# A change to a kernel

A Trainium2 kernel in raw Bass. Each change is traced through the code before it is run; then its result is given, and at the end why.

## The inputs

The reference program's inputs, by name, type and shape:

~~~text
x: float32 [4, 256, 256]
cond_2048: float32 [4, 256]
L0_cond_W_emb: float32 [256, 512]
L0_cond_b_emb: float32 [512]
L0_cond_g_norm: float32 [256]
L0_cond_W_qkv: float32 [256, 768]
L0_cond_g_q: float32 [16]
L0_cond_g_k: float32 [16]
L0_cond_W_out: float32 [256, 256]
L0_attn_W_qkv: float32 [256, 768]
L0_attn_W_out: float32 [256, 256]
L0_attn_b_out: float32 [256]
L0_ffn_w_gate: float32 [256, 1024]
L0_ffn_w_up: float32 [256, 1024]
L0_ffn_w_down: float32 [1024, 256]
L1_cond_W_ih: float32 [256, 768]
L1_cond_W_hh: float32 [256, 768]
L1_cond_b_ih: float32 [768]
L1_cond_b_hh: float32 [768]
L1_attn_w_qkv: float32 [256, 768]
L1_attn_w_o: float32 [256, 256]
L1_cond2_rms_weight: float32 [256]
L1_cond2_Wk: float32 [256, 256]
L1_cond2_Wo: float32 [256, 256]
L1_cond2_ln_gamma: float32 [256]
L1_cond2_ln_beta: float32 [256]
L1_ffn_Wr: float32 [256, 1]
L1_ffn_br: float32 [1]
L1_ffn_W1: float32 [256, 1024]
L1_ffn_b1: float32 [1024]
L1_ffn_W2: float32 [1024, 256]
L1_ffn_b2: float32 [256]
~~~

## The kernel

This version passes the check below. Parts that the changes do not touch are left out, as marked.

~~~python
from contextlib import ExitStack
import numpy as np
import concourse.bass as bass
from concourse import mybir
ALU = mybir.AluOpType
ACT = mybir.ActivationFunctionType
AX = mybir.AxisListType
F32 = mybir.dt.float32
BF16 = mybir.dt.bfloat16
I32 = mybir.dt.int32
P = 128
B, S, D = 4, 256, 256
NH, HD = 16, 16
# ... lines 14 to 19 left out
HC = NH * 32 // P
# ... lines 21 to 32 left out
def shape_constants():
# ... lines 34 to 43 left out
    inv = (np.float32(1.0) / np.float32(10000.0) ** (np.arange(0, HD, 2, dtype=np.float32) / np.float32(HD))).astype(np.float32)
    for t in range(ST):
        ang = ((t * P + p).astype(np.float32)[:, None] * inv[None, :]).astype(np.float32)
# ... lines 47 to 52 left out
def build(nc, d, out):
    ctx = ExitStack()
    with ctx:
        def sb(name, shape, dt=F32):
            return ctx.enter_context(nc.sbuf_tensor(name, shape, dt))
        def psum(name, shape=(P, 512), dt=F32):
            return ctx.enter_context(nc.psum_tensor(name, list(shape), dt))
        def sem(name):
            return ctx.enter_context(nc.semaphore(name))
# ... lines 62 to 68 left out
        shared = sb("shared", [P, 4 * HC * S])
        w_kt = shared[:, 0:KC * FF].rearrange("p (c n) -> p c n", c=KC)
        w_down = shared[:, KC * FF:].rearrange("p (c n) -> p c n", c=FC)
# ... lines 72 to 96 left out
        grids = sb("grids", [P, 4 * B * S])
        grid, x0, wt0, wt1 = (grids[:, B * S * n:B * S * (n + 1)].rearrange("p (b s) -> p b s", b=B) for n in range(4))
        work = sb("work", [P, 6144])
        npair = work[:, 4096:5248]
        g_row = [a.rearrange("p (u g n) -> p u g n", u=32, g=2) for a in (big_flat[:, 0:4096], grids[:, :])]
        def part(at, *shape):
# ... lines 103 to 105 left out
            return work[:, at:at + n].rearrange(f"p ({lhs}) -> p {lhs}", **dict(zip(names, shape)))
# ... lines 107 to 115 left out
        qT = sb("qT", [P, HC, S])
# ... lines 117 to 121 left out
        prob = [work[:, 3072 + 512 * k:3584 + 512 * k] for k in range(4)] + [probs_b[:, k, :] for k in range(4)]
        oq = part(5120, NH // 4, S)
        rinv = sb("rinv", [P, ST, NH])
        o_sb = sb("o_sb", [P, ST, D])
        sums = sb("sums", [P, NT])
        rstd = sb("rstd", [P, NT])
        adaA = sb("adaA", [P, KC, B])
        adaB = sb("adaB", [P, KC, B])
        banks8 = psum("banks8", (P, 8 * 512))
        bank = [banks8[:, 512 * k:512 * (k + 1)] for k in range(8)]
        pS, pT, pO, pM = bank[0:2], bank[2:4], bank[4], bank[5:8]
        ident = cst[:, C_ID:C_ID + P]
        amax = sb("amax", [P, B * ST, 3])
        amax3 = sb("amax3", [P, 3])
        gmax = sb("gmax", [P, 3])
        scl = sb("scl", [P, 3])
        inv = sb("inv", [P, 3])
        sscale = sb("sscale", [P, 1])
        ident16 = sb("ident16", [P, P], BF16)
        as16 = lambda a: a.bitcast(BF16)
# ... lines 142 to 149 stand in the diff
        kTs = [shared[:, 1024 * n:1024 * (n + 1)].rearrange("p (g s) -> p g s", g=HC) for n in range(2)]
        qTs = [qT, shared[:, 2048:3072].rearrange("p (g s) -> p g s", g=HC)]
        qRs = [shared[:, 3072 + S * n:3072 + S * (n + 1)] for n in range(2)]
        quads = [work[:, 3072:5120], probs_b[:, :, :].rearrange("p a b -> p (a b)")]
        quad_s = banks8[:, 0:2048]
        pR, pX, pY = pM
        big_end = big_flat[:, 5120:6144]
        c_qkp = [qkp, shared[:, 0:KC * FF].rearrange("p (t h e) -> p t h e", t=ST, e=32)]
        c_vs = [v_sb, big_end.rearrange("p (t h e) -> p t h e", t=ST, e=VW)]
        c_kT = [grids[:, 1024 * n:1024 * (n + 1)].rearrange("p (g s) -> p g s", g=HC) for n in range(2)]
        c_qT = [qT, grids[:, 2048:3072].rearrange("p (g s) -> p g s", g=HC)]
        c_qR = [grids[:, 3072 + S * n:3072 + S * (n + 1)] for n in range(2)]
        c_p = [work[:, 1536 * n:1536 * (n + 1)].rearrange("p (j x) -> p j x", j=4) for n in range(2)]
        raw = part(3072, ST, 2 * D)
        turned = part(4096, ST, 2 * D)
        quad_c = quad_s.rearrange("p (j x) -> p j x", j=4)
        zero8 = sb("zero8", [P, ST, 4])
# ... lines 167 to 171 left out
        hid, sgm, kept = (work[:, FF * n:FF * (n + 1)] for n in range(3))
# ... lines 173 to 183 left out
        pre_n = sb("pre_n", [P, 16])
        nzh = sb("nzh", [P, 24])
        ld_x = sem("ld_x")
        ld_c = sem("ld_c")
        ld_w1 = sem("ld_w1")
        ld_g = sem("ld_g")
        rd_pe, rd_act, rd_dve, rd_pool = sem("rd_pe"), sem("rd_act"), sem("rd_dve"), sem("rd_pool")
        dve_step, act_step, pool_step = sem("dve_step"), sem("act_step"), sem("pool_step")
        zero_ok = sem("zero_ok")
        s_sums, s_rstd, s_xr, s_ada, s_adat = sem("s_sums"), sem("s_rstd"), sem("s_xr"), sem("s_ada"), sem("s_adat")
        s_xt, s_xtc = sem("s_xt"), sem("s_xtc")
        s_ms = sem("s_ms")
        (a_s, a_max, a_r, a_re, a_k, a_exp, a_v, a_oqc, a_ot, a_on, a_otc, a_qkv, a_qkvc, a_sq, a_ms, a_qkn, a_t, a_t0c, a_tq1c, a_tk1c,
         a_q2, a_q2x, a_q2c, a_w, a_wotc, a_wpc, a_root, a_rq) = (sem("a_" + n) for n in (
            "s max r re k exp v oqc ot on otc qkv qkvc sq ms qkn t t0c tq1c tk1c q2 q2x q2c w wotc wpc root rq").split())
        (c_s, c_m, c_r, c_re, c_k, c_e, c_v, c_oqc, c_ot, c_on, c_otc, c_pj, c_x, c_qkv, c_qc, c_vc, c_rot, c_t, c_tc, c_td) = (sem("c_" + n) for n in (
            "s m r re k e v oqc ot on otc pj x qkv qc vc rot t tc td").split())
# ... lines 201 to 208 stand in the diff
        ld_hh, ld_w3, ld_f, g_zero, g_zero5 = sem("ld_hh"), sem("ld_w3"), sem("ld_f"), sem("g_zero"), sem("g_zero5")
        g_h, g_hist, g_rm, g_nm, g_zm, g_tr, g_tn, g_tz, g_sr, g_sz, g_th, g_pn, g_zh, g_gi, g_ni, g_gd, g_nd, g_act, g_g2, g_sdr, g_sdn, g_sdz, g_open, g_row0 = (sem("g_" + n) for n in (
            "h hist rm nm zm tr tn tz sr sz th pn zh gi ni gd nd act g2 sdr sdn sdz open row0").split())
        (f_wtc, f_ks, f_x3, f_x3b, f_kr, f_aexp, f_yT, f_rs8, f_lnn, f_fxc, f_wexp, f_gelu, f_pe, f_dve) = (sem("f_" + n) for n in (
            "wtc ks x3 x3b kr aexp yT rs8 lnn fxc wexp gelu pe dve").split())
        in_order = (("wt", 2), ("keys", 1), ("x3", 4), ("srow", 1), ("attb", 1), ("proj", 1), ("y", 4), ("dot", 1), ("lb", 1), ("wrow", 1), ("fx", 1), ("selT", 1),
                    ("h1", 2), ("twc", 1), ("ol", 1), ("sc", 4))
        before = {n: sum(c for _, c in in_order[:k]) for k, (n, _) in enumerate(in_order)}
        def from_pe(name, n):
            return before[name] + n
        of_dve = (("kms", 1), ("score", 1), ("sh", 1), ("att", 1), ("attd", 1), ("projc", 1), ("yd", 4), ("var", 1), ("nm", 1), ("dg", 1), ("sel", 1), ("wsh", 1), ("tw", 1),
                  ("selTc", 1), ("xw", 1), ("out", 4))
        dve_before = {n: sum(c for _, c in of_dve[:k]) for k, (n, _) in enumerate(of_dve)}
        def from_dve(name, n):
            return dve_before[name] + n
        brT = sb("brT", [P, KC, B * NBLK])
        rowv = sb("rowv", [P, 7, D])
# ... lines 226 to 241 left out
        selT = work[:, 2048:2048 + S]
        kscr, xw = (work[:, 4096 + D * n:4096 + D * (n + 1)] for n in (1, 2))
# ... lines 244 to 261 left out
        def keep_warm(n, bank):
            for _ in range(n):
                nc.tensor.matmul(bank[:, :], zero16[:, 0:P], zero16[:, :], start=True, stop=True, skip_group_check=True)
# ... lines 265 to 273 left out
        def phase1_pe(pe):
# ... lines 275 to 279 left out
            def v_in(b):
                for t in range(ST):
                    for k in range(KC):
                        mm = nc.tensor.matmul(pR[:, t * D:(t + 1) * D], xnT[:, k, b * S + t * P:b * S + (t + 1) * P], w_qkv1[:, k, 2 * D:3 * D],
                                              start=(k == 0), stop=(k == KC - 1), skip_group_check=True)
                mm.then_inc(a_qkv, 1)
            def heads_in(b, side, half):
                pe.wait_ge(a_qkn, 2 * b + 2)
                if half == 0:
# ... lines 289 to 292 left out
                    if b >= 2:
                        pe.wait_ge((a_q2x, a_q2c)[side], (b - 1, 2 * b - 3)[side])
                elif b == 0 and side == 0:
                    pe.wait_ge(a_qkvc, 3)
                out = pR if half else (pX, pY)[side]
                for c in range(2):
                    for t in range(ST):
                        h0 = side * NH + 4 * (2 * half + c)
# ... lines 301 to 303 left out
            def scores(b, g):
# ... lines 305 to 314 left out
                for t in range(ST):
                    for j in range(4):
                        r = slice(32 * j, 32 * j + 32)
                        mm = nc.tensor.matmul(bank[j][:, t * S:(t + 1) * S], qTs[b % 2][r, g, t * P:(t + 1) * P], kTs[b % 2][r, g, :],
                                              start=True, stop=True, skip_group_check=True)
                mm.then_inc(a_s, 1)
            def rows_again(b, g):
# ... lines 322 to 334 left out
                for t in range(ST):
                    mm = nc.tensor.transpose(pR[:, t * P:(t + 1) * P], qkps[b % 2][:, t, 4 * g:4 * g + 4, :].rearrange("p h e -> p (h e)"), ident)
                mm.then_inc(a_r, 1)
            def by_key(b, g):
                G = 4 * b + g
                pe.wait_ge(a_re, G + 1)
                for t in range(ST):
                    for j in range(4):
                        r = slice(32 * j, 32 * j + 32)
                        mm = nc.tensor.matmul(bank[j][:, t * S:(t + 1) * S], kTs[b % 2][r, g, t * P:(t + 1) * P], qRs[G % 2][r, :],
                                              start=True, stop=True, skip_group_check=True)
                mm.then_inc(a_k, 1)
# ... lines 347 to 367 left out
            def out_cols(b):
                pe.wait_ge(a_on, b + 1)
                for c in range(KC):
                    for t in range(ST):
                        mm = nc.tensor.transpose(pR[:, c * S + t * P:c * S + (t + 1) * P], o_sb[:, t, c * P:(c + 1) * P], ident)
# ... lines 373 to 381 left out
            def second_v(b):
                for t in range(ST):
                    for k in range(KC):
                        mm = nc.tensor.matmul(pR[:, t * D:(t + 1) * D], oT[:, k, t * P:(t + 1) * P], w_qkv2[:, k, 2 * D:3 * D],
                                              start=(k == 0), stop=(k == KC - 1), skip_group_check=True)
                mm.then_inc(a_q2, 1)
            def fused_weights(m):
# ... lines 389 to 391 left out
                if m == 1:
                    for n in range(KC):
                        for k in range(KC):
                            mm = nc.tensor.matmul(pR[:, n * D:(n + 1) * D], oT[:, k, n * P:(n + 1) * P], w_qkv2[:, k, 2 * D:3 * D],
# ... lines 396 to 400 left out
            for k in range(KC):
                for m in range(KC):
                    mm = nc.tensor.transpose(bank[3][:, k * D + m * P:k * D + (m + 1) * P], w_out1[:, m, k * P:(k + 1) * P], ident)
            mm.then_inc(a_w, 1)
            keep_warm(6, bank[0])
            for side in range(2):
                heads_in(0, side, 0)
            for b in range(B):
# ... lines 409 to 454 left out
                if b + 1 < B:
                    for side in range(2):
                        heads_in(b + 1, side, 0)
# ... lines 458 to 471 left out
        def phase1_act(act):
            def qk_out(b, t):
# ... lines 474 to 476 left out
                nc.scalar.copy(tmp[:, t, :], (pX, pY)[t][:, :]).then_inc(a_qkvc, 1)
            def v_out(b):
                act.wait_ge(a_qkv, 3 * b + 3)
                nc.scalar.copy(vs[b % 2][:, :, :, 0:HD], pR[:, :].rearrange("p (t h e) -> p t h e", t=ST, e=HD)).then_inc(a_qkvc, 1)
            def out_of_groups(b, n):
                act.wait_ge(a_v, 4 * b + 2 * n + 2)
                nc.scalar.copy(oq[:, 2 * n:2 * n + 2, :].rearrange("p g s -> p (g s)"), pO[:, :]).then_inc(a_oqc, 1)
            def out_cols_out(b):
                act.wait_ge(a_ot, 3 * b + 3)
                nc.scalar.copy(oT[:, :, :].rearrange("p a b -> p (a b)"), pR[:, :]).then_inc(a_otc, 1)
            def second_out(b):
                act.wait_ge(a_q2, 3 * b + 2)
                nc.scalar.copy(big[:, ST * b + 1, 0:2 * D], pY[:, :]).then_inc(a_q2c, 1)
            def second_v_out(b):
                act.wait_ge(a_q2, 3 * b + 3)
                nc.scalar.copy(big[:, ST * b:ST * b + ST, 2 * D:3 * D], pR[:, :].rearrange("p (a b) -> p a b", a=ST)).then_inc(a_q2c, 1)
# ... lines 493 to 503 left out
            nc.scalar.copy(oT[:, :, :].rearrange("p a b -> p (a b)"), bank[3][:, :]).then_inc(a_wotc, 1)
            for b in range(B):
                for g in range(4):
                    if g == 0:
                        act.wait_ge(a_t, 4 * b + 3)
                        nc.scalar.activation(qTs[b % 2][:, 2:4, :].rearrange("p a b -> p (a b)"), pR[:, :], ACT.Identity, scale=g_col[:, 0:1]).then_inc(a_tq1c, 1)
# ... lines 510 to 524 left out
                    act.wait_ge(a_k, 4 * b + g + 1)
# ... lines 526 to 533 left out
        def phase1_pool(pool):
# ... lines 535 to 549 left out
                for dst, idx, w in ((gmats[b], x0, wt0), (gm1, ix1, wt1)):
                    for k in range(KC):
                        a = nc.gpsimd.tensor_scalar(dst[:, k, :], idx[:, b, :], cst[:, C_PART + k:C_PART + k + 1], None, ALU.is_equal)
                    ch.done(a)
                    for k in range(KC):
                        a = nc.gpsimd.tensor_tensor(dst[:, k, :], dst[:, k, :], w[:, b, :], ALU.mult)
                    ch.done(a)
                nc.gpsimd.tensor_tensor(gmats[b], gmats[b], gm1, ALU.add).then_inc(e_gm, 1)
                pool.wait_ge(e_gm, b + 1)
            pool.wait_ge(a_qkvc, 2)
            pool.wait_ge(a_rq, 1)
            rows_of(0, 1)
            pool.wait_ge(e_grid, 1)
            for b in range(B):
                resampling(b)
                if b + 1 < B:
                    normalised(b + 1)
            pool.wait_ge(a_qkn, 2 * B)
# ... lines 568 to 580 stand in the diff
            chain = Chain(v, dve_step, n0)
            def mean_squares(b, tiles):
                for t in tiles:
                    v.wait_ge(a_sq, 2 * b + t + 1)
                    a = nc.vector.tensor_reduce(ssq[:, t, :], sq[:, t, :].rearrange("p (h e) -> p h e", e=HD), AX.X, ALU.add)
                    chain.done(a)
                if ST - 1 in tiles:
                    nc.vector.tensor_scalar(nrm[:, :, :], ssq[:, :, :], 1.0 / HD, 1e-6, ALU.mult, ALU.add).then_inc(a_ms, 1)
            def heads_out(b):
                v.wait_ge(a_t, 4 * b + 1)
                nc.vector.tensor_scalar(qTs[b % 2][:, 0:2, :].rearrange("p a b -> p (a b)"), pX[:, :], g_col[:, 0:1], None, ALU.mult).then_inc(a_t0c, 1)
                v.wait_ge(a_t, 4 * b + 2)
                nc.vector.tensor_copy(kTs[b % 2][:, 0:2, :].rearrange("p a b -> p (a b)"), pY[:, :]).then_inc(a_t0c, 1)
            def late_keys(b):
                v.wait_ge(a_t, 4 * b + 4)
                nc.vector.tensor_copy(kTs[b % 2][:, 2:4, :].rearrange("p a b -> p (a b)"), pR[:, :]).then_inc(a_tk1c, 1)
            def out_normalised(b):
                v.wait_ge(a_ot, 3 * b + 2)
# ... lines 599 to 628 left out
            heads_out(0)
            for b in range(B):
                for g in range(4):
# ... lines 632 to 635 left out
                    if G == 3:
# ... lines 637 to 639 left out
                        nc.vector.tensor_tensor(w_qkv2[:, :, 2 * D:3 * D], w_qkv2[:, :, 2 * D:3 * D], pR[:, :].rearrange("p (m n) -> p m n", m=KC), ALU.add).then_inc(a_wpc, 1)
                    v.wait_ge(a_r, G + 1)
                    nc.vector.tensor_scalar(qRs[G % 2], pR[:, 0:S], g_col[:, 0:1], None, ALU.mult).then_inc(a_re, 1)
                    if g == 0:
                        late_keys(b)
# ... lines 645 to 656 left out
                    elif b + 1 < B:
                        heads_out(b + 1)
# ... lines 659 to 663 left out
            largest_of(NT - 2, slice(0, 2))
            v.wait_ge(a_q2c, 2 * B - 1)
            largest_of(NT - 1, slice(0, 2))
            v.wait_ge(a_q2c, 2 * B)
            for t in range(NT - 2, NT):
                largest_of(t, slice(2, 3))
            v.sem_inc(rd_dve, 4)
            phase2_dve(v, chain.n0 + chain.n)
        LEAD, Q = 8, 4 * B
        def phase2_pe(pe):
            def heads_in(b, side):
                pe.wait_ge(p_qk, b + 1)
                if side and b:
                    pe.wait_ge(p_tc, 2 * b + 1)
                elif b >= 3:
                    pe.wait_ge(e_xgc, b - 2)
                out = pR if side and b == 0 else pX
                for g in range(4):
                    for t in range(ST):
                        h0 = side * NH + 4 * g
                        mm = nc.tensor.transpose(out.bitcast(BF16)[:, g * S + t * P:g * S + (t + 1) * P],
                                                 qkp16s[b % 2][:, t, h0:h0 + 4, :].rearrange("p h e -> p (h e)"), ident16[:, :])
                mm.then_inc(p_t, 1)
# ... lines 687 to 700 stand in the diff
                b, g = divmod(G, 4)
                pe.wait_ge(p_split, G + 1)
                if G:
                    pe.wait_ge(a_re, Q + G)
                for t in range(ST):
                    mm = nc.tensor.transpose(pY.bitcast(BF16)[:, t * P:(t + 1) * P], qkp16s[b % 2][:, t, 4 * g:4 * g + 4, :].rearrange("p h e -> p (h e)"),
                                             ident16[:, :])
                mm.then_inc(a_r, 1)
            def by_key(H):
# ... lines 710 to 722 stand in the diff
                b, g = divmod(G, 4)
                pe.wait_ge(a_exp, Q + 4 * G + 4)
                if g == 0:
                    pe.wait_ge(p_v8, b + 1)
                if g % 2 == 0 and G:
                    pe.wait_ge(a_oqc, 2 * B + G // 2)
                for t in range(ST):
                    for j in range(4):
                        mm = nc.tensor.matmul(pR[32 * j:32 * j + 32, (g % 2) * S:(g % 2 + 1) * S], vs[b % 2][:, t, 4 * g + j, :],
                                              prob[(4 * G + j) % 8][:, t * S:(t + 1) * S], start=(t == 0), stop=(t == ST - 1), skip_group_check=True)
                mm.then_inc(a_v, 1)
            def out_rows(b, t):
                if t == 0:
# ... lines 736 to 741 stand in the diff
                    pe.wait_ge(a_on, B + 2 * b + 1)
                out = bank[0] if t and b == B - 1 else pX
                for g in range(4):
                    mm = nc.tensor.transpose(out[:, g * P:(g + 1) * P], oq[:, g, t * P:(t + 1) * P], ident)
                mm.then_inc(a_ot, 1)
            def out_cols(b):
                pe.wait_ge(a_on, B + 2 * b + 2)
                for c in range(KC):
                    for t in range(ST):
                        mm = nc.tensor.transpose(pX[:, c * S + t * P:c * S + (t + 1) * P], o_sb[:, t, c * P:(c + 1) * P], ident)
                mm.then_inc(a_ot, 1)
            def resample(b, out):
                pe.wait_ge(e_gm, b + 1)
                pe.wait_ge(p_x, b + 1)
                for m in range(KC):
                    for k in range(KC):
                        mm = nc.tensor.matmul(out[:, m * S:(m + 1) * S], gmats[b][:, k, m * P:(m + 1) * P], xT[:, k, b * S:(b + 1) * S],
                                              start=(k == 0), stop=(k == KC - 1), skip_group_check=True)
                mm.then_inc(e_xg, 1)
            def projected(b):
# ... lines 762 to 766 left out
                mm.then_inc(p_proj, 1)
# ... lines 768 to 772 left out
            pe.wait_ge(p_inv, 1)
            for side in range(2):
                heads_in(0, side)
# ... lines 776 to 790 left out
                if b >= 1 and h == 7:
                    out_cols(b - 1)
                if b >= 1 and h == 9:
                    projected(b - 1)
                if b >= 1 and h == 12:
                    resample(b - 1, pX)
            values(4 * B - 1)
            keep_warm(3, bank[1])
            for t in range(ST):
                out_rows(B - 1, t)
            keep_warm(3, bank[1])
            out_cols(B - 1)
            projected(B - 1)
            keep_warm(6, bank[1])
            resample(B - 1, pY)
            pe.wait_ge(e_xg, B)
            pe.sem_inc(rd_pe, 4)
            phase3_pe(pe)
# ... lines 809 to 815 stand in the diff
                    act.wait_ge(a_ot, 3 * B + 3 * (b - 1) + 2)
                nc.scalar.copy(oq[:, 2 * n:2 * n + 2, :].rearrange("p g s -> p (g s)"), pR[:, :]).then_inc(a_oqc, 1)
            def regather(b, src):
                act.wait_ge(e_xg, b + 1)
                nc.scalar.copy(xg[:, :, :, TILE * b:TILE * (b + 1)].rearrange("p t m u -> p m t u"),
                               src[:, :].rearrange("p (m t u) -> p m t u", m=KC, t=TILES)).then_inc(e_xgc, 1)
            def out_cols_out(b):
                act.wait_ge(a_ot, 3 * B + 3 * b + 3)
                nc.scalar.copy(oT[:, :, :].rearrange("p a b -> p (a b)"), pX[:, :]).then_inc(a_otc, 1)
            def scaled(b, qs, done):
                for q in qs:
                    a = nc.scalar.activation(of_batch(b, q, q + 1), of_batch(b, q, q + 1), ACT.Identity, scale=inv[:, q:q + 1])
                a.then_inc(done, 1)
            act.wait_ge(p_inv, 1)
            for b in range(1, 3):
# ... lines 831 to 837 stand in the diff
            for H in range(B * NH):
                b, h = divmod(H, NH)
                act.wait_ge(a_k, Q + H + 1)
                if H >= 8:
                    act.wait_ge(a_v, Q + H // 4 - 1)
                nc.scalar.activation(prob[H % 8], bank[3 + H % 2], ACT.Exp, scale=sscale[:, 0:1]).then_inc(a_exp, 1)
                if b + 1 < B and h in (0, 2):
                    heads_out(b + 1, h // 2)
                if b >= 1 and h == 1:
                    out_of_groups(b - 1, 1)
                if h == 9:
                    out_of_groups(b, 0)
                if b >= 1 and h == 7:
                    out_cols_out(b - 1)
                if b >= 1 and h == 12:
                    regather(b - 1, pX)
            out_of_groups(B - 1, 1)
            out_cols_out(B - 1)
# ... lines 856 to 864 left out
        def phase2_pool(pool):
            ch = Chain(pool, pool_step, 1)
            def pushed(b, q0, q1):
                pool.wait_ge((p_e, p_ev)[q0 == 2], b + 1)
# ... lines 869 to 871 left out
            def rounded_qk(b):
                if b >= 2:
                    pool.wait_ge(a_r, Q + 4 * b - 4)
                    ch.done(nc.gpsimd.memset(qkp16s[b % 2][:, :, 0:NH, HD:HD + 3], 0.0))
                for t in range(ST):
                    a = nc.gpsimd.tensor_tensor(qkp16s[b % 2][:, t, :, 0:HD], of_batch(b, 0, 2)[:, t, :].rearrange("p (h e) -> p h e", e=HD),
                                                exps(b, 0, 2)[:, t, :].rearrange("p (h e) -> p h e", e=HD), ALU.subtract)
                a.then_inc(p_qk, 1)
            def rounded_v(b):
                if b >= 2:
                    pool.wait_ge(a_v, Q + 4 * b - 4)
                for t in range(ST):
                    a = nc.gpsimd.tensor_tensor(vs[b % 2][:, t, :, 0:HD], of_batch(b, 2, 3)[:, t, :].rearrange("p (h e) -> p h e", e=HD),
                                                exps(b, 2, 3)[:, t, :].rearrange("p (h e) -> p h e", e=HD), ALU.subtract)
                a.then_inc(p_v8, 1)
            def split(G):
                b, g = divmod(G, 4)
                h = slice(4 * g, 4 * g + 4)
                part_of = lambda n: qkp16s[b % 2][:, :, h, HD + n]
                pool.wait_ge(a_max, Q + 4 * G + 4)
                ch.done(nc.gpsimd.tensor_tensor(part_of(0), nraw[:, :, h], zero8[:, :, :], ALU.add))
# ... lines 893 to 898 stand in the diff
                split(4 * b)
                if b == 0:
                    pushed(0, 2, 3)
                    rounded_v(0)
                if b + 1 < B:
                    pushed(b + 1, 2, 3)
                split(4 * b + 1)
                if b + 1 < B:
                    rounded_v(b + 1)
                split(4 * b + 2)
                if b + 2 < B:
                    pushed(b + 2, 0, 2)
                split(4 * b + 3)
                if b + 2 < B:
                    rounded_qk(b + 2)
            pool.wait_ge(p_v8, B)
            pool.wait_ge(p_qk, B)
            for a in g_row:
                nc.gpsimd.memset(a[:, :, :, :], 0.0).then_inc(g_row0, 1)
            pool.wait_ge(p_split, 4 * B)
            pool.sem_inc(rd_pool, 4)
            phase3_pool(pool, ch.n0 + ch.n)
        def phase2_dve(v, n1):
            chain = Chain(v, dve_step, n1)
            v.wait_ge(e_gm, B)
            def exponents(b, q0, q1, done):
                e, y = exps(b, q0, q1), of_batch(b, q0, q1)
                if b >= 2:
                    v.wait_ge((p_qk, p_v8)[q0 == 2], b - 1)
                chain.done(nc.vector.tensor_scalar(e.bitcast(I32), y.bitcast(I32), EXP_BITS, None, ALU.bitwise_and))
                return nc.vector.tensor_scalar(e, e, 2.0 ** -6, 1.5 * 2.0 ** 20, ALU.max, ALU.mult).then_inc(done, 1)
            def top(H):
                b, h = divmod(H, NH)
                v.wait_ge(a_s, Q + H + 1)
# ... lines 933 to 938 stand in the diff
                    v.wait_ge(a_k, Q + 4 * G - 4)
                nc.vector.tensor_copy(qR16s[G % 2], pY.bitcast(BF16)[:, 0:S]).then_inc(a_re, 1)
            def out_normalised(b, t):
                v.wait_ge(a_ot, 3 * B + 3 * b + t + 1)
                x = (bank[0] if t and b == B - 1 else pX)[:, :].rearrange("p (h e) -> p h e", e=32)
                chain.done(nc.vector.reciprocal(rinv[:, t, :], x[:, :, HD]))
                if b and t == 0:
                    v.wait_ge(a_ot, 3 * B + 3 * b)
                nc.vector.scalar_tensor_tensor(o_sb[:, t, :].rearrange("p (h e) -> p h e", e=HD), x[:, :, 0:HD], scl[:, 2:3], bcast_heads(rinv[:, t, :]),
                                               ALU.mult, ALU.mult).then_inc(a_on, 1)
            def projected_out(b):
                v.wait_ge(p_proj, b + 1)
                for c in range(KC):
                    a = nc.vector.scalar_tensor_tensor(xT[:, c, b * S:(b + 1) * S], pX[:, c * S:(c + 1) * S], b_out2[:, c:c + 1],
                                                       xT[:, c, b * S:(b + 1) * S], ALU.add, ALU.add)
                a.then_inc(p_x, 1)
            nc.vector.tensor_reduce(amax3[:, :], amax[:, :, :].rearrange("p t g -> p g t"), AX.X, ALU.max).then_inc(s_am, 1)
            v.wait_ge(s_gmax, 1)
            chain.done(nc.vector.tensor_reduce(gmax[0:3, 0:1], pX[0:3, 0:P], AX.X, ALU.max))
            nc.vector.tensor_copy(tw[0:3, :], gmax[0:3, 0:1].broadcast_to([3, P])).then_inc(s_am, 1)
            v.wait_ge(s_gmax, 2)
            chain.done(nc.vector.tensor_scalar(scl[:, :], pX[:, S:S + 3], 1.0 / FP8_MAX, None, ALU.mult))
            nc.vector.reciprocal(inv[:, :], scl[:, :]).then_inc(p_inv, 1)
            chain.done(nc.vector.scalar_tensor_tensor(sscale[:, :], scl[:, 0:1], float(HD) ** -0.5, scl[:, 1:2], ALU.mult, ALU.mult))
            v.wait_ge(p_inv, 1)
            for q in range(2):
                a = nc.vector.tensor_scalar(of_batch(0, q, q + 1), of_batch(0, q, q + 1), inv[:, q:q + 1], None, ALU.mult)
            chain.done(a)
# ... lines 967 to 981 stand in the diff
                    top(H + LEAD)
                if H % 4 == 2 and 0 <= H + 2 < B * NH:
                    rows_out((H + 2) // 4)
                if H in (-6, -3):
                    v.wait_ge(p_yv, (H + 6) // 3 + 1)
                    exponents((H + 6) // 3, 2, 3, p_ev)
                if b >= 0 and b + 2 < B and h == 2:
                    v.wait_ge(p_y, b + 2)
                    exponents(b + 2, 0, 2, p_e)
# ... lines 991 to 996 stand in the diff
                    projected_out(b - 1)
            for t in range(ST):
                out_normalised(B - 1, t)
            projected_out(B - 1)
            v.wait_ge(p_x, B)
            v.sem_inc(rd_dve, 4)
            phase3_dve(v, chain.n0 + chain.n)
        bank_r, bank_n, bank_z = pS[0], pS[1], pT[0]
        bank_a, bank_b, bank_c, bank_d, bank_x = pT[1], pO, pM[0], pM[1], pM[2]
        zr, zz, signs = bank_x[:, 0:16], bank_x[:, 16:208], bank_x[:, 208:210]
        def h_at(t):
            return 24 * (0 if t == 0 else 1 + (t - 1) % RING)
        def h_col(t, c):
            return h_ring[:, h_at(t):h_at(t) + 24].rearrange("p (b x) -> p b x", b=B)[:, :, 3 * c + 2]
        def blocks(a, e, w=2):
            return a.rearrange("p (r m x) -> p m r x", r=32, m=KC, x=w)[:, :, :, e]
        def every(a, e, w=2):
# ... lines 1014 to 1021 left out
        def phase3_pe(pe):
            def hidden_in(tile, n, up, ks=range(KC)):
# ... lines 1024 to 1032 left out
                bank = ((bank_d, bank_b), (bank_c, bank_a))[n][up]
                for k in ks:
                    mm = nc.tensor.matmul(bank[:, :], xg[:, tile, k, :], w_gate[:, k, n * 512:(n + 1) * 512] if not up else w_up[2 * k + n],
# ... lines 1036 to 1078 left out
            def gate(t, bank, g, seed, done):
                pe.wait_ge(seed, t + 1)
                for c in range(KC):
                    for j in range(4):
                        mm = nc.tensor.matmul(bank[32 * j:32 * j + B, 0:64], h_col(t, c),
# ... lines 1084 to 1103 left out
            for bank in (bank_r, bank_n, bank_z):
                mm = nc.tensor.matmul(bank[:, 0:64], zero16[:, 0:P], zero16[:, 0:64], start=True, stop=True, skip_group_check=True)
# ... lines 1106 to 1129 left out
        def phase3_act(act):
# ... lines 1131 to 1135 left out
            def gate_copy(tile, n):
                nc.scalar.copy(hid[:, 512 * n:512 * (n + 1)], (bank_d, bank_c)[n][:, :]).then_inc(e_gc, 1)
            def up_copy(tile, n):
# ... lines 1139 to 1141 left out
                nc.scalar.copy(kept[:, 512 * n:512 * (n + 1)], (bank_b, bank_a)[n][:, :]).then_inc(e_uc, 1)
            def by_hidden_out(tile, n):
# ... lines 1144 to 1146 left out
                nc.scalar.copy(keptT[:, 4 * n:4 * n + 4, :].rearrange("p c s -> p (c s)"), (bank_c, bank_d)[n][:, :]).then_inc(e_trc, 1)
# ... lines 1148 to 1154 left out
            def seed(bank, rows, done):
                return nc.scalar.copy(bank[:, 0:64], rows).then_inc(done, 1)
# ... lines 1157 to 1367 left out
        AT = (slice(0, P), slice(P, 3 * P))
# ... lines 1369 to 1378 left out
        def phase5_pe(pe):
# ... lines 1380 to 1397 left out
            def head_tile(out, b, side, half, t):
                for c in range(2):
                    h0 = side * NH + 4 * (2 * half + c)
                    mm = nc.tensor.transpose(out[:, c * S + t * P:c * S + (t + 1) * P], c_qkp[b % 2][:, t, h0:h0 + 4, :].rearrange("p h e -> p (h e)"), ident)
                return mm
            def heads_in(b, side, half):
                if half == 0 and side == 0:
# ... lines 1405 to 1411 left out
                elif side == 0:
# ... lines 1413 to 1418 left out
                for t in range(ST):
                    mm = head_tile((pX, pY)[side], b, side, half, t)
                mm.then_inc(c_t, 1)
            def scores(G):
# ... lines 1423 to 1428 left out
                for n in range(2):
                    if G:
                        pe.wait_ge(c_e, 2 * G - 1 + n)
                    for j in (2 * n, 2 * n + 1):
                        for t in range(ST):
                            nc.tensor.matmul(bank[j][:, AT[t].stop - P:AT[t].stop], ident16[:, :], later16[:, :], start=(t == 0), stop=False, skip_group_check=True)
                for t in range(ST):
                    for j in range(4):
                        r = slice(32 * j, 32 * j + 32)
                        mm = nc.tensor.matmul(bank[j][:, AT[t]], c_qT[b % 2][r, g, t * P:(t + 1) * P], c_kT[b % 2][r, g, 0:P * (t + 1)],
                                              start=False, stop=True, skip_group_check=True)
                mm.then_inc(c_s, 1)
            def rows_again(G):
# ... lines 1442 to 1446 left out
                for n, t in enumerate((1, 0)):
                    pe.wait_ge(c_m, 2 * G + n + 1)
                    mm = nc.tensor.transpose(pR[:, t * P:(t + 1) * P], c_qkp[b % 2][:, t, 4 * g:4 * g + 4, :].rearrange("p h e -> p (h e)"), ident)
                mm.then_inc(c_r, 1)
            def by_key(G):
                b, g = divmod(G, 4)
                for t in range(ST):
                    for j in range(4):
                        nc.tensor.matmul(bank[j][:, AT[t].stop - P:AT[t].stop], later16[:, :], ident16[:, :], start=(t == 0), stop=False, skip_group_check=True)
                pe.wait_ge(c_re, G + 1)
                for t in range(ST):
                    for k in range(t + 1):
                        for j in range(4):
                            r = slice(32 * j, 32 * j + 32)
                            o = AT[t].start + k * P
                            mm = nc.tensor.matmul(bank[j][:, o:o + P], c_kT[b % 2][r, g, k * P:(k + 1) * P], c_qR[G % 2][r, t * P:(t + 1) * P],
# ... lines 1463 to 1490 left out
            def out_cols(b):
                pe.wait_ge(c_on, 2 * b + 2)
                for c in range(KC):
                    for t in range(ST):
                        mm = nc.tensor.transpose((pX if b + 1 < B else pR)[:, c * S + t * P:c * S + (t + 1) * P], o_sb[:, t, c * P:(c + 1) * P], ident)
# ... lines 1496 to 1511 left out
            for n, w in enumerate((wk, wo)):
                for hc in range(KC):
                    for kc in range(KC):
                        mm = nc.tensor.transpose(bank[n][:, hc * D + kc * P:hc * D + (kc + 1) * P], w[:, kc, hc * P:(hc + 1) * P], ident)
                mm.then_inc(f_pe, 1)
            keep_warm(6, bank[2])
            pe.wait_ge(c_vc, 1)
            for t in range(ST):
                pe.wait_ge(c_rot, t + 1)
                if t:
# ... lines 1522 to 1525 left out
                    head_tile(pR, 0, 0, 1, 1).then_inc(c_t, 1)
                    head_tile(pO, 0, 1, 1, 1).then_inc(c_t, 1)
                else:
                    head_tile(pR, 0, 0, 1, 0)
                    head_tile(pO, 0, 1, 1, 0)
                    keep_warm(6, bank[2])
            keep_warm(3, bank[2])
# ... lines 1533 to 1562 left out
            keep_warm(3, bank[0])
            for t in range(ST):
                out_rows(B - 1, t)
            keep_warm(4, bank[0])
            out_cols(B - 1)
            keep_warm(3, bank[0])
# ... lines 1569 to 1572 left out
        def phase5_act(act):
            def qk_out(b, t):
# ... lines 1575 to 1577 left out
                nc.scalar.copy(raw[:, t, :], (pX, pY)[t][:, :]).then_inc(c_qc, 1)
            def v_out(b):
# ... lines 1580 to 1582 left out
                nc.scalar.copy(c_vs[b % 2][:, :, :, 0:HD], (pY if b else pO)[:, :].rearrange("p (t h e) -> p t h e", t=ST, e=HD)).then_inc(c_vc, 1)
            def heads_out(b, side, half, src):
                act.wait_ge(c_t, 4 * b + 2 * half + side + 1)
                if b >= 2 and half == 0:
                    act.wait_ge(c_k, 4 * b - 4)
                nc.scalar.copy((c_qT, c_kT)[side][b % 2][:, 2 * half:2 * half + 2, :].rearrange("p g s -> p (g s)"), src[:, :]).then_inc(c_tc, 1)
            def out_of_groups(b, n):
# ... lines 1590 to 1592 left out
                nc.scalar.copy(oq[:, 2 * n:2 * n + 2, :].rearrange("p g s -> p (g s)"), pO[:, :]).then_inc(c_oqc, 1)
            def out_cols_out(b):
# ... lines 1595 to 1597 left out
                nc.scalar.copy(oT[:, :, :].rearrange("p a b -> p (a b)"), (pX if b + 1 < B else pR)[:, :]).then_inc(c_otc, 1)
            def exps(G):
# ... lines 1600 to 1602 left out
                for j in (slice(0, 2), slice(2, 4)):
# ... lines 1604 to 1606 left out
            for n, w in enumerate((wkT, woT)):
                act.wait_ge(f_pe, from_pe("wt", n + 1))
                nc.scalar.copy(w[:, :, :], bank[n].rearrange("p (a b) -> p a b", a=KC)).then_inc(f_wtc, 1)
            for half in range(2):
                heads_out(0, 1, half, (pY, pO)[half])
            for G in range(4 * B):
                b, g = divmod(G, 4)
                if g == 0 and b:
                    heads_out(b, 0, 1, pX)
                    heads_out(b, 1, 1, pY)
                if g == 1 and b + 1 < B:
                    qk_out(b + 1, 1)
                if g == 3 and b + 1 < B:
                    heads_out(b + 1, 0, 0, pX)
                    heads_out(b + 1, 1, 0, pY)
# ... lines 1622 to 1651 left out
        def phase5_dve(v, n3):
# ... lines 1653 to 1658 left out
            def rows_out(G):
# ... lines 1660 to 1662 left out
                nc.vector.tensor_copy(c_qR[G % 2][:, :], pR[:, 0:S]).then_inc(c_re, 1)
# ... lines 1664 to 1691 left out
            for half in range(2):
                v.wait_ge(c_t, 2 * half + 1)
                nc.vector.tensor_copy(c_qT[0][:, 2 * half:2 * half + 2, :].rearrange("p g s -> p (g s)"), (pX, pR)[half][:, :]).then_inc(c_td, 1)
# ... lines 1695 to 1715 left out
        def phase6_pe(pe):
# ... lines 1717 to 1752 left out
            of = lambda t: slice(TOPK * (t // ST), TOPK * (t // ST + 1))
# ... lines 1754 to 1782 left out
            for t in range(ST):
                for b in range(B):
                    r = slice(TOPK * b, TOPK * (b + 1))
# ... lines 1786 to 1788 left out
        def phase6_act(act):
# ... lines 1790 to 1792 left out
            for n in range(4):
                act.wait_ge(f_pe, from_pe("x3", n + 1))
                nc.scalar.copy(x3[:, 2 * n:2 * n + 2, :], (pS[0], pS[1], pT[0], pT[1])[n][:, :].rearrange("p (a b) -> p a b", a=2)).then_inc(f_x3, 1)
# ... lines 1796 to 1824 left out
        def phase6_dve(v, n4):
# ... lines 1826 to 1846 left out
            v.wait_ge(f_pe, from_pe("proj", 1))
# ... lines 1848 to 1869 left out
            unused = lambda n: work[:, FF + n * D:FF + (n + 1) * D]
# ... lines 1871 to 2093 left out
~~~

## The check

Each version is built for the chip and then run in the instruction-level simulator with its race detector on. The run must end, and the outputs must be finite and agree with the reference within bounds. A version can fail by a data race, a semaphore race, a deadlock, NaN or inf, wrong values, a read of memory that it has not written, or a refusal by the build. The simulator fills memory that was never written with NaN and refuses most reads of bytes that still belong to an earlier tile.

## Change 1, to the kernel above

~~~diff
--- before.py
+++ after.py
@@ -142,8 +142,9 @@
         qkp16s = [as16(qkp[:, :, :, :].rearrange("p t h e -> p (t h e)"))[:, ST * 2 * NH * 32 * n:ST * 2 * NH * 32 * (n + 1)].rearrange("p (t h e) -> p t h e", t=ST, e=32)
                   for n in range(2)]
         qT16s = [as16(qT[:, :, :].rearrange("p c s -> p (c s)"))[:, HC * S * n:HC * S * (n + 1)].rearrange("p (c s) -> p c s", c=HC) for n in range(2)]
-        kT16s = [as16(shared[:, HC * S // 2 * n:HC * S // 2 * (n + 1)]).rearrange("p (c s) -> p c s", c=HC) for n in range(2)]
-        qR16s = [as16(shared[:, HC * S + S // 2 * n:HC * S + S // 2 * (n + 1)]) for n in range(2)]
+        k_home = (work[:, 0:4 * HC * S // 2], shared[:, 0:4 * HC * S // 2])
+        k16s = [[as16(a[:, HC * S // 2 * j:HC * S // 2 * (j + 1)]) for j in range(4)] for a in k_home]
+        qR16s = [as16(grids[:, 3072 + S // 2 * n:3072 + S // 2 * (n + 1)]) for n in range(2)]
         e16s = [grids[:, ST * 3 * D * n:ST * 3 * D * (n + 1)] for n in range(2)]
         qkps = [qkp, w_gate[:, :, :].rearrange("p c n -> p (c n)").rearrange("p (t h e) -> p t h e", t=ST, e=32)]
         vs = [v_sb, work[:, 2048:3072].rearrange("p (t h e) -> p t h e", t=ST, e=VW)]
@@ -201,8 +202,8 @@
         s_out = sem("s_out")
         ld_b, ld_ud, ld_w2 = sem("ld_b"), sem("ld_ud"), sem("ld_w2")
         s_am, s_gmax = sem("s_am"), sem("s_gmax")
-        (p_const, p_inv, p_y, p_yv, p_e, p_ev, p_qk, p_v8, p_t, p_tc, p_split, p_proj, p_x) = (sem("p_" + n) for n in (
-            "const inv y yv e ev qk v8 t tc split proj x").split())
+        (p_const, p_inv, p_y, p_yv, p_e, p_ev, p_qk, p_v8, p_t, p_tc, p_kd, p_split, p_proj, p_x) = (sem("p_" + n) for n in (
+            "const inv y yv e ev qk v8 t tc kd split proj x").split())
         (e_grid, e_gm, e_xg, e_xgc, e_gate, e_up, e_gc, e_uc, e_hid, e_kept0, e_kept1, e_tr, e_trc, e_dn, e_x2, p_step, gm_step) = (sem("e_" + n) for n in (
             "grid gm xg xgc gate up gc uc hid kept0 kept1 tr trc dn x2 pstep gmstep").split())
         e_kept = (e_kept0, e_kept1)
@@ -568,13 +569,14 @@
             nc.gpsimd.tensor_copy(ident16[:, :], ident).then_inc(p_const, 1)
             nc.gpsimd.tensor_copy(later16[:, :], cst[:, C_CAUS:C_CAUS + P]).then_inc(p_const, 1)
             nc.gpsimd.memset(zero8[:, :, :], 0.0).then_inc(p_const, 1)
+            nc.gpsimd.memset(k_home[0], 0.0).then_inc(p_const, 1)
             pool.wait_ge(a_r, 4 * B - 4)
             pool.wait_ge(a_t, 4 * B - 4)
             nc.gpsimd.memset(qkp[:, :, :, :], 0.0).then_inc(p_const, 1)
-            pool.wait_ge(p_const, 4)
+            pool.wait_ge(p_const, 5)
             for a in qkp16s:
                 nc.gpsimd.memset(a[:, :, NH:2 * NH, HD:HD + 3], 1.0).then_inc(p_const, 1)
-            pool.wait_ge(p_const, 6)
+            pool.wait_ge(p_const, 7)
             pool.sem_inc(rd_pool, 4)
             phase2_pool(pool)
         def phase1_dve(v, n0):
@@ -687,14 +689,14 @@
             def scores(H):
                 b, h = divmod(H, NH)
                 g, j = divmod(h, 4)
-                r = slice(32 * j, 32 * j + 32)
                 if H >= 3:
                     pe.wait_ge(a_max, Q + H - 2)
                 if h == 0:
                     pe.wait_ge(p_tc, 2 * b + 2)
+                    pe.wait_ge(p_kd, b + 1)
                 keep_warm(2 if H < LEAD else 0, bank[H % 3])
                 for t in range(ST):
-                    mm = nc.tensor.matmul(bank[H % 3][:, t * S:(t + 1) * S], qT16s[b % 2][r, g, t * P:(t + 1) * P], kT16s[b % 2][r, g, :],
+                    mm = nc.tensor.matmul(bank[H % 3][:, t * S:(t + 1) * S], qT16s[b % 2][:, g, t * P:(t + 1) * P], k16s[b % 2][j][:, g * S:(g + 1) * S],
                                           start=True, stop=True, skip_group_check=True)
                 mm.then_inc(a_s, 1)
             def rows_again(G):
@@ -710,13 +712,12 @@
                 b, h = divmod(H, NH)
                 g, j = divmod(h, 4)
                 G = H // 4
-                r = slice(32 * j, 32 * j + 32)
                 if j == 0:
                     pe.wait_ge(a_re, Q + G + 1)
                 if H >= 2:
                     pe.wait_ge(a_exp, Q + H - 1)
                 for t in range(ST):
-                    mm = nc.tensor.matmul(bank[3 + H % 2][:, t * S:(t + 1) * S], kT16s[b % 2][r, g, t * P:(t + 1) * P], qR16s[G % 2][r, :],
+                    mm = nc.tensor.matmul(bank[3 + H % 2][:, t * S:(t + 1) * S], k16s[b % 2][j][:, g * S + t * P:g * S + (t + 1) * P], qR16s[G % 2],
                                           start=True, stop=True, skip_group_check=True)
                 mm.then_inc(a_k, 1)
             def values(G):
@@ -736,6 +737,7 @@
                     pe.wait_ge(a_oqc, 2 * B + 2 * b + 2)
                     if b + 2 < B:
                         pe.wait_ge(p_tc, 2 * b + 6)
+                        pe.wait_ge(p_kd, b + 3)
                     else:
                         pe.wait_ge(e_xgc, b)
                 elif b + 1 < B:
@@ -809,7 +811,14 @@
         def phase2_act(act):
             def heads_out(b, side):
                 act.wait_ge(p_t, 2 * b + side + 1)
-                nc.scalar.copy((qT16s, kT16s)[side][b % 2].rearrange("p g s -> p (g s)"), pX.bitcast(BF16)).then_inc(p_tc, 1)
+                if side == 0:
+                    nc.scalar.copy(qT16s[b % 2].rearrange("p g s -> p (g s)"), pX.bitcast(BF16)).then_inc(p_tc, 1)
+                else:
+                    act.wait_ge(p_const, 4 if b == 0 else 8)
+                    for j in range(2 if b else 1):
+                        r = slice(32 * j, 32 * j + 32)
+                        a = nc.scalar.copy(k16s[b % 2][j][r, :], (pX if b else pR).bitcast(BF16)[r, :])
+                    a.then_inc(p_tc, 1)
             def out_of_groups(b, n):
                 act.wait_ge(a_v, Q + 4 * b + 2 * n + 2)
                 if n == 0 and b:
@@ -831,7 +840,8 @@
                 scaled(b, (0, 1), p_y)
             for b in range(2):
                 scaled(b, (2,), p_yv)
-            heads_out(0, 0)
+            for side in range(2):
+                heads_out(0, side)
             scaled(3, (0, 1), p_y)
             for b in range(2, B):
                 scaled(b, (2,), p_yv)
@@ -893,6 +903,8 @@
                 ch.done(nc.gpsimd.tensor_tensor(nraw[:, :, h], nraw[:, :, h], part_of(0), ALU.subtract))
                 ch.done(nc.gpsimd.tensor_tensor(part_of(1), nraw[:, :, h], zero8[:, :, :], ALU.add))
                 nc.gpsimd.tensor_tensor(part_of(2), nraw[:, :, h], part_of(1), ALU.subtract).then_inc(p_split, 1)
+            pool.wait_ge(a_k, Q)
+            nc.gpsimd.memset(k_home[1], 0.0).then_inc(p_const, 1)
             pushed(1, 0, 2)
             rounded_qk(1)
             for b in range(B):
@@ -933,6 +945,13 @@
                 if b and h % 4 == 0:
                     v.wait_ge(p_split, 4 * (b - 1) + h // 4 + 1)
                 nc.vector.tensor_reduce(nraw[:, :, h], bank[H % 3].rearrange("p (t k) -> p t k", t=ST), AX.X, ALU.max, negate=True).then_inc(a_max, 1)
+            def late_keys(b):
+                v.wait_ge(p_t, 2 * b + 2)
+                v.wait_ge(p_const, 4 if b == 0 else 8)
+                for j in range(2 if b else 1, 4):
+                    r = slice(32 * j, 32 * j + 32)
+                    a = nc.vector.tensor_copy(k16s[b % 2][j][r, :], (pX if b else pR).bitcast(BF16)[r, :])
+                a.then_inc(p_kd, 1)
             def rows_out(G):
                 v.wait_ge(a_r, Q + G + 1)
                 if G >= 2:
@@ -967,15 +986,14 @@
             exponents(0, 0, 2, p_e)
             v.wait_ge(p_e, 1)
             chain.done(nc.vector.tensor_tensor(of_batch(0, 0, 2), of_batch(0, 0, 2), exps(0, 0, 2), ALU.add))
-            v.wait_ge(p_const, 6)
+            v.wait_ge(p_const, 7)
             for t in range(ST):
                 a = nc.vector.tensor_tensor(qkp16s[0][:, t, :, 0:HD], of_batch(0, 0, 2)[:, t, :].rearrange("p (h e) -> p h e", e=HD),
                                             exps(0, 0, 2)[:, t, :].rearrange("p (h e) -> p h e", e=HD), ALU.subtract)
             a.then_inc(p_qk, 1)
             v.wait_ge(p_y, 1)
             exponents(1, 0, 2, p_e)
-            v.wait_ge(p_t, 2)
-            nc.vector.tensor_copy(kT16s[0].rearrange("p g s -> p (g s)"), pR.bitcast(BF16)).then_inc(p_tc, 1)
+            late_keys(0)
             for H in range(-LEAD, B * NH):
                 b, h = divmod(H, NH)
                 if H + LEAD < B * NH:
@@ -991,6 +1009,8 @@
                 if b >= 0 and b + 2 < B and h == 8:
                     v.wait_ge(p_yv, b + 3)
                     exponents(b + 2, 2, 3, p_ev)
+                if b >= 0 and b + 1 < B and h == 3:
+                    late_keys(b + 1)
                 if b >= 1 and h in (4, 6):
                     out_normalised(b - 1, (h - 4) // 2)
                 if b >= 1 and h == 10:
~~~

### Trace

**1. The diff, hunk by hunk.**
- Views: `kT16s` becomes `k16s`, four copies for each parity. HC = 4 and S = 256, so each copy is 512 fp32 columns (1024 bf16). Homes are `work[:, 0:2048]` and `shared[:, 0:2048]`. `qR16s` moves from `shared[:, 1024:1280]` to `grids[:, 3072:3328]`.
- New semaphore `p_kd`.
- Phase 1 Pool: memset of `k_home[0]`, and `p_const` waits of 5 and 7.
- `scores` and `by_key`: contraction over all 128 partitions, with a `p_kd` wait in `scores`.
- `out_rows`: a `p_kd` wait before pX is reused.
- ACT `heads_out`: the key side is written by quadrant. Side 1 of batch 0 joins ACT.
- Phase 2 Pool: `wait_ge(a_k, Q)`, then memset of `k_home[1]`.
- DVE: `late_keys`, called once before the loop and at h == 3; the old copy from pR is removed.

**2. Shapes and values.** `k16s[p][j][:, g*S:(g+1)*S]` stays in 0:1024 for g = 0..3. `k16s[..][j]` gets only rows 32j..32j+31; the other rows come from the zero memset. A contraction over 128 rows therefore adds zero terms outside head j, provided qT and qR are finite, and both are full transposes of the zero-filled `qkp`. The output is 256 columns for each t, so one bank holds both t. The quadrant copies read 1024 bf16 from a 2 KiB bank and write 1024 bf16 to SBUF, with matching start quadrants. These operands are legal.

**3. `p_const` counts.** Pool increments run: ident16 1, later16 2, zero8 3, `k_home[0]` 4, `qkp` 5, the two ones-memsets 6 and 7, `k_home[1]` 8. `wait_ge(p_const, 5)` covers the `qkp` memset and 7 covers both ones-memsets. Batch 0 keys need 4. They also come behind `p_t`, behind `p_qk` 1, behind DVE's wait for 7. Later batches need 8, the last increment. The counts close.

**4. Does `k_home[0]` overwrite live phase 1 data?** The memset follows the wait for `a_qkn` at 2B. The printed phase 1 users of `work` (`vs[1]` 2048:3072, `quads` from 3072, `oq` from 5120) lie above 2048. The lines placing the other parts are left out, so nothing is concluded about them.
`k_home[1]` covers the two `kTs`; `wait_ge(a_k, Q)` with Q = 16 is met after the last phase 1 by-key matmul, and MATMULs complete in program order per the Trainium skill's TensorE page. That closes.

**5. Can the new waits lock?** DVE before the loop waits for `p_t` 2; PE issues both `heads_in(0, side)` after `p_inv` and `p_qk` 1, with DVE's increment of `p_qk` already issued. ACT takes side 0, then side 1. In a middle trip, b = 1, h = 3, H = 19: DVE has done `top(27)` before `late_keys(2)`, which waits for `p_t` 6. PE's side 1 transpose needs `p_tc` 5, made by ACT at H = 16. PE's exact placement of `heads_in` is left out, but scores up to H = 30 need only `a_max` for 27, so slack exists. `late_keys(1)` needs `p_const` 8, whose Pool wait is on phase 1 only. No cycle shows in the printed lines.

**6. Reuse of pX and of `k16s`.** ACT reads quadrants 0 and 1 of pX while DVE reads 2 and 3. The Trainium skill's PSUM page says different quadrants of one bank do not collide. The next PE writer, `out_rows(b, 0)`, waits for `p_tc` 2b+6 and `p_kd` b+3, which are the key copies of batch b+2. With b = 0, those are 6 and 3, the final increments of batch 2. For `k16s[0]` at batch 2, the old readers end at H = 15. ACT's writes come after `a_k` Q+17. DVE's come after `p_t` 6, which PE reaches only after `p_tc` 5, itself after `a_k` Q+17. Both are ordered.

**7. The new home of `qR16s`, at its start.** Columns 3072:3328 lie in `wt1`, read by Pool in `resampling`. `phase2_dve` begins with `v.wait_ge(e_gm, B)`, so Pool's last use of `w[:, b, :]` precedes DVE's first `tensor_copy(qR16s[G % 2], ...)`. `e16s` occupies 0:1536 and 1536:3072, so the two are disjoint. Between slots, `v.wait_ge(a_k, Q + 4 * G - 4)` covers G−2's readers: for G = 2 it asks for Q+4, all of G = 0. The start closes.

**8. The new home at its end: who next writes `grids`?** `g_row = [... for a in (big_flat[:, 0:4096], grids[:, :])]`. The second is all 4·B·S = 4096 columns, hence 3072:3328 too. Pool's last lines are:
`pool.wait_ge(p_v8, B)`, `pool.wait_ge(p_qk, B)`, `for a in g_row: nc.gpsimd.memset(a[:, :, :, :], 0.0).then_inc(g_row0, 1)`.
Those two waits protect `e16s`, the printed phase 2 resident of `grids` before the change. Is there any wait on `a_k` or `a_re` before the memset? On Pool, the last trip (b = 3) ends with `split(15)`, which waits for `a_max` Q+64, that is, the maxima of the last group. Then come `p_v8` 4 and `p_qk` 4, both met by earlier work. Then the memsets. There is no wait on `a_k` beyond Q.

On the other side, PE's `rows_again(15)` waits for `p_split` 16, made by Pool's `split(15)`. DVE's `rows_out(15)` waits for `a_r` Q+16 and writes `qR16s[1]`, `grids[:, 3200:3328]`. PE's `by_key(60..63)` reads it, spread over the last four heads. So DVE's write and those reads come after `split(15)`, and Pool's memset also comes after it, with no edge between the two.

**9. Could another edge order them?** `pool.wait_ge(p_split, 4 * B)` stands after the memsets and counts Pool's own increments. `g_row0` is raised by the memset; `rows_out` and `by_key` show no wait for it, nor would one help DVE finish first. The first memset, over `big_flat[:, 0:4096]`, delays Pool but orders nothing. PE reads for G = 14 (`qR16s[0]`) are equally unprotected, because `split(15)` needs scores up to H = 63, issued LEAD = 8 heads ahead of `by_key`. The pair is therefore unordered on every schedule. If the memset lands before the last reads, the last heads also get zero queries.

**10. Weighing.** The keys, counts, quadrants and waits close where printed. The moved `qR16s` does not: Pool's whole-`grids` memset is unordered with DVE's `rows_out(15)` and PE's last `by_key` reads. The race detector is expected to report this in SBUF before the outputs are compared; wrong values would only be its consequence. The forecast is a data race.

Verdict before the run: it fails with a data race (chance of passing: 4 in 100).

### Result

The version failed with a data race.

~~~text
RaceCondition: Single-core race (core 0)
WRITE(grids) without proper synchronization with prior op READ(grids) which is PE instruction #1199, but this WRITE is only synchronized with PE instructions through #1189.
Prior Instruction I-1835 :  PE Matmult out=[dt.float32@banks8_set+2304:[[4096, 128], [1, 256]]] in=[dt.bfloat16@grids_set+6144:[[8192, 128], [1, 256]], dt.bfloat16@shared_set+1664:[[8192, 128], [1, 128]]] start_tensor_calc=True stop_tensor_calc=True tile_size=(128, 128) tile_position=(0, 0)  update:S[a_k]++1
Current Instruction I-15072 :  PL Memset out=[dt.float32@grids_set:[[4096, 128], [1, 4096]]] mode=Const constant=0  update:S[g_row0]++1
~~~

## Trying a fix

Step 8 found this fault. PE #1199 is a `by_key` matmul reading `qR16s[0]` at bf16 offset 6144, fp32 column 3072; Pool's 4096-column `g_row` memset is ordered only through PE #1189. One `a_k` wait before the memsets must cover every phase 2 `by_key`.

~~~diff
--- before.py
+++ after.py
@@ -926,4 +926,5 @@
             pool.wait_ge(p_v8, B)
             pool.wait_ge(p_qk, B)
+            pool.wait_ge(a_k, Q + B * NH)
             for a in g_row:
                 nc.gpsimd.memset(a[:, :, :, :], 0.0).then_inc(g_row0, 1)
~~~

`by_key` raises `a_k` once a head, so Q + 64 counts the last read of both slots; those reads follow DVE's writes through `a_re`. `split(15)` is already issued, so PE, ACT and DVE can reach that count without a later Pool step unless a left-out line waits for `g_row0`. The likelier risk is a hidden clash of the larger key homes in `work` or `shared` with left-out phase 3 users. A pass is favoured. Chance of passing: 82 in 100.

The patched version passed the check.

The pass confirms the forecast: `a_k` at Q + 64 orders Pool's memset after the last read, nothing waits in a circle, and no clash over `work` or `shared` showed. The patched version was not run on a chip. It cures the fault and keeps the change whole. Standing before the loop, the wait also holds back the `big_flat` memset, giving up its overlap with the last `by_key` reads. The forecast left left-out waits on `g_row0` open.

## Why change 1 failed

The deciding rule is in the message: a write must be ordered after the earlier read. Before the change, `qR16s` lay in `shared[:, 1024:1280]`, which `g_row` does not touch. A chip is exposed too: the Trainium skill's overview says engines run in parallel and synchronize only through semaphores, so zeros could replace queries. No chip was run.

The trace in hindsight. The forecast was right, with the right cause. Step 8 decided it by finding that the final memset covers the moved rows while Pool waits for no late `by_key`. Its worked pair was G = 15; the message names a read of `qR16s[0]` against the keys of g = 2 in an odd batch, which here is G = 14, the group that step 9 added.

Step 9's claim that scores are issued `LEAD` = 8 heads ahead on PE, and step 5's finding of slack around `heads_in`, rest on a PE loop that is left out. Step 4 left the lower part of `work` open. The patched version keeps every hunk of the change, so its pass settles, in the simulator, the doubts in steps 4 and 5 over `k_home` and the new waits, though no hunk was tested alone. The zero queries foreseen in step 9 were not seen in a run. Its sentence on them is also too wide: where the memset lands before the write of `rows_out(15)`, G = 15 still reads its own queries, and these stay behind in columns of `grids` that the memset had zeroed.

To carry over. When a scratch view moves into another buffer, look for every later write that touches the view's bytes, such as a memset preparing the next phase, and check that it is ordered after the view's last reads and writes and not just after those of the previous residents.
